# A change to a kernel

A Trainium2 kernel in raw Bass. Each change is traced through the code before it is run; then its result is given, and at the end why.

## The inputs

From the reference program:

~~~python
kernel_name = 'mk_gnn_resnorm_d2_gnn_r16_2f83c0'
~~~

The reference program's inputs, by name, type and shape:

~~~text
x: float32 [2500, 128]
src: int32 [82500]
dst: int32 [82500]
edge_attr_100: float32 [82500, 100]
edge_weight: float32 [82500]
L0_gnn_mlp_w1: float32 [6, 100, 128]
L0_gnn_mlp_b1: float32 [6, 128]
L0_gnn_mlp_w2: float32 [6, 128, 128]
L0_gnn_mlp_b2: float32 [6, 128]
L0_gnn_conv_w1: float32 [6, 128, 128]
L0_gnn_conv_w2: float32 [6, 128, 128]
L0_gnn_conv_b2: float32 [6, 128]
L0_gnn_lin_w: float32 [6, 128, 128]
L0_gnn_lin_b: float32 [6, 128]
L1_gnn_W1: float32 [3, 128, 128]
L1_gnn_b1: float32 [3, 128]
L1_gnn_W2: float32 [3, 128, 128]
L1_gnn_b2: float32 [3, 128]
L1_gnn_eps: float32 [3]
~~~

## The kernel

This version passes the check below. Parts that the changes do not touch are left out, as marked.

~~~python
import concourse.bass as bass
from concourse import mybir
from contextlib import ExitStack
import math
P = 128
N = 2500
E = 82500
F = 128
G = 100
L0 = 6
L1 = 3
TPG = 4
GE = TPG * P
M = 4
# ... lines 15 to 30 left out
BG = -(-REAL // (L0 * NIT))
BT = BG * TPG
NG = BG * L0 * NIT
# ... lines 34 to 40 left out
WIN, PWIN = 32, 128
KMAX = N // WIN + 1
CH = 512
NCH = -(-N // CH)
NP = NCH * CH
START_MAX = N
NCOL = N + WIN
AGG = N + PWIN
NB = NP // P
# ... lines 50 to 55 left out
EARLY_FROM = 2 * CH
# ... lines 57 to 64 left out
LN_EPS = 1e-5
# ... lines 66 to 76 left out
def gnn_program(nc, xT_d, srcc_d, dst_d, plan_d, ew_d, attr_d, rec_d, edge_w_d, b2_d, first_w_d, node_w_d, gin_w_d,
                ident_d, iota_d, out_d):
    f32, i32, bf16, i16 = mybir.dt.float32, mybir.dt.int32, mybir.dt.bfloat16, mybir.dt.int16
    ACT, ALU, AX = mybir.ActivationFunctionType, mybir.AluOpType, mybir.AxisListType
# ... lines 81 to 85 left out
    with ExitStack() as ctx:
# ... lines 87 to 90 left out
        def sem(name):
            return ctx.enter_context(nc.semaphore(name))
        def slot_sems(name, n=M):
            return [sem(f"{name}{i}") for i in range(n)]
        hT = sb("hT", [P, NP])
        aggT = sb("aggT", [P, AGG])
        ident_lane = sb("ident_lane", [P, P + 1])
        ident, lane = ident_lane[:, 0:P], ident_lane[:, P:P + 1]
        mean_mat = sb("mean_mat", [P, P])
        ones_row = sb("ones_row", [1, P])
        iota = sb("iota", [P, NB * WIN + 1], i16)
        half_col = sb("half_col", [P, 1])
        half_pi = sb("half_pi", [P, 1])
        eps_col = sb("eps_col", [P, 1])
        early_now = sb("early_now", [P, NIT], i32)
        slack = sb("slack", [P, 1])
        sorted_dst = sb("sorted_dst", [P, 1])
# ... lines 108 to 113 stand in the diff
        eps1 = sb("eps1", [P, 1])
        rel = sb("rel", [P, NG * TPG])
        cut = sb("cut", [P, NG * TPG])
        base_f = sb("base_f", [P, NG])
        base_i = sb("base_i", [P, NG], i32)
# ... lines 119 to 133 left out
        counts = sb("counts", [P, NB + 1, NCOL], bf16)
        src_all = sb("src_all", [P, NG * TPG], i32)
        scratch = counts[:, :, :].rearrange("p b n -> p (b n)").bitcast(f32)
# ... lines 137 to 139 left out
        TABLES, ALL = (4 * TPG + 5) * NG, (NB + 1) * NCOL // 2
# ... lines 141 to 166 left out
        pair_hot = sb("pair_hot", [P, 2, NB * WIN], bf16)
        upper = low_hot[:, 0, :]
        dst_hot = sb("dst_hot", [P, 2, TPG, WIN], bf16)
        ones_mat = sb("ones_mat", [P, P], bf16)
# ... lines 171 to 176 left out
        most_edges = sb("most_edges", [P, NCH + 1])
# ... lines 178 to 181 left out
        xT = buffers[:, 0:NCH, :].rearrange("p c n -> p (c n)")
# ... lines 183 to 185 left out
        src_f, block_f, limits = (spare[:, spare_at + i * RT:spare_at + i * RT + n] for i, n in
                                  enumerate((RT, RT, BLOCKS + 1)))
# ... lines 188 to 190 left out
        stage = rows[:, 0:NCH, :]
# ... lines 192 to 200 left out
        xc = sb("xc", [P, 2, GE])
        first_w = xc[:, 1, 0:F]
        ex_msg = sb("ex_msg", [P, 4, GE])
        ex, msg = ex_msg[:, 0:2, :], ex_msg[:, 2:4, :]
        stage_one, step_one = ex[:, 0, :], ex[:, 1, :]
        hid = sb("hid", [P, 3, GE])
        lg = msg
# ... lines 208 to 211 left out
        lo = ex_msg[:, :, :].rearrange("p b n -> p (b n)").bitcast(bf16)[:, 0:NP]
        hi, mid, lo = parts = [hi_mid[:, 0, :], hi_mid[:, 1, :], lo]
        ps_h, ps_w, (ps_a, ps_g) = (psum(name, 2) for name in ("ps_h", "ps_w", "ps_a"))
        ps_turn = [ps_a, ps_g]
        ps_rank = ps_h + ps_w + ps_turn
# ... lines 217 to 222 stand in the diff
        ends_reduced, cosine_done, ready = sem("ends_reduced"), sem("cosine_done"), sem("ready")
        length_set, rec_in, perm_clear = sem("length_set"), sem("rec_in"), sem("perm_clear")
        buckets_set, rank_sum, rank_used = sem("buckets_set"), sem("rank_sum"), sem("rank_used")
        rec_set, scattered, pends_set, pends_reduced = (sem(s) for s in
            ("rec_set", "scattered", "pends_set", "pends_reduced"))
# ... lines 228 to 253 left out
        proj_done, proj_copied = sem("proj_done"), sem("proj_copied")
        n_prod1, n_clamp, n_exp, n_act, n_ssp, n_prod2 = (sem(s) for s in
            ("n_prod1", "n_clamp", "n_exp", "n_act", "n_ssp", "n_prod2"))
        turned, staged, rest_done = sem("turned"), sem("staged"), sem("rest_done")
# ... lines 258 to 265 stand in the diff
            ("each_idx", "each_rows", "each_hot", "each_agg", "each_add", "each_slice"))
        table_blocks = [bass.AP(tensor=t.tensor, offset=0, ap=[[F, P], [BLK * F, BLOCKS], [1, F]]) for t in table_d]
        table_rows = [t.rearrange("(c j p) f -> c p j f", j=CH // P, p=P) for t in table_d]
        def load_starts(engine, starts, first, most):
# ... lines 270 to 326 left out
        def nodes_in(c):
            return min(CH, N - c * CH)
        def col(t, c):
            return t[:, c * CH:(c + 1) * CH]
# ... lines 331 to 337 left out
        def _(sp):
# ... lines 339 to 343 left out
            sp.dma_start(hT[:, :], xT_d).then_inc(first_in, 16)
            sp.dma_start(plan, plan_d).then_inc(plan_in, 16)
            def edge_weights(layer):
                sp.dma_start(edge_w[:, :], edge_w_d[bass.ds(layer, 1)].rearrange("a p t -> (a p) t")
# ... lines 348 to 361 left out
            def store_turned(g):
                sp.wait_ge(perm_kept, g + 1)
                sp.dma_start(attrp_d[g], ex[0:G1, g % 2, :]).then_inc(perm_stored[g % 2], 16)
# ... lines 365 to 412 left out
            sp.wait_ge(add_done[(U - 1) % M], L0 * (K * (NIT * J)) + PRIME)
            sp.dma_start(xT, xT_d).then_inc(x_in, 16)
            sp.wait_ge(node_w_in, 16 * (L0 + 1))
            sp.wait_ge(proj_done, (L0 + 1) * NCH)
# ... lines 417 to 421 left out
        def _(pool):
# ... lines 423 to 425 left out
            pool.memset(ones_mat[:, :], 1.0).then_inc(consts_set, 1)
            pool.memset(mean_mat[:, :], 1.0 / F).then_inc(consts_set, 1)
            pool.memset(eps_col[:, :], LN_EPS).then_inc(consts_set, 1)
            pool.memset(ex[:, :, :], 0.0).then_inc(consts_set, 1)
# ... lines 430 to 468 left out
            with pool.If(most > COUNT_MAX):
                with pool.Fori(0, L1) as g:
                    pool.wait_ge(table_in, g * (16 * NCH) + (L0 + 2) * (16 * NCH))
# ... lines 472 to 483 left out
        def _(pe):
# ... lines 485 to 488 left out
            def project(d, c, m, copied):
                pe.wait_ge(proj_copied, copied)
                for j in range(CH // P):
                    mm = pe.matmul(ps_t[d % 2][:, j * P:(j + 1) * P], hT[:, c * CH + j * P:c * CH + (j + 1) * P],
                                   m, start=True, stop=True)
                mm.then_inc(proj_done, 1)
# ... lines 495 to 508 left out
            for g in range(NP_GROUPS):
# ... lines 510 to 516 left out
                for t in range(TPG):
                    mm = pe.matmul(ps_w[g % 2][:, t * P:(t + 1) * P], xc[:, g % 2, t * P:(t + 1) * P], ident,
                                   start=True, stop=True)
                mm.then_inc(perm_turned, 1)
            pe.wait_ge(perm_kept, NP_GROUPS)
            K = load_passes(pe)
            def select_rows(uses, it, u, layer):
# ... lines 524 to 528 left out
                for t in range(TPG):
                    mm = pe.matmul(ps_g[:, t * F:(t + 1) * F], select[:, u // M % 2, t * P:(t + 1) * P],
                                   table[:, bass.ds(starts[t], F)], start=True, stop=True)
                mm.then_inc(select_done, 1)
            def second_product(uses, it, u, layer):
# ... lines 534 to 537 left out
                for t in range(TPG):
                    mm = pe.matmul(ps_w[u % 2][:, t * F:(t + 1) * F], hid[:, u % 2, t * P:(t + 1) * P],
                                   edge_w[:, EW_W2:EW_W2 + F], start=False, stop=(t == TPG - 1), skip_group_check=True)
                mm.then_inc(mm2_done[u % M], 1)
            def aggregate(uses, u):
# ... lines 543 to 546 left out
                for t in range(TPG):
                    if permuted(u):
                        mm = pe.matmul(ps_a[:, t * PWIN:(t + 1) * PWIN], msg[:, u % 2, t * F:(t + 1) * F], phot[:, t, :],
                                       start=True, stop=True)
                    else:
                        mm = pe.matmul(ps_a[:, 0:WIN], msg[:, u % 2, t * F:(t + 1) * F], hot[:, u % M * TPG + t, :],
                                       start=(t == 0), stop=(t == TPG - 1))
                mm.then_inc(agg_done[u % M], 1)
            def count_tile(uses, q):
# ... lines 556 to 563 left out
                pe.matmul(ps_c[t * WIN:(t + 1) * WIN, NB * WIN:(NB + 1) * WIN], ones_mat[:, 0:WIN], dst_hot[:, j % 2, t, :],
                          start=False, stop=(t == TPG - 1), skip_group_check=True).then_inc(tile_counted[t], 1)
            def chunk_prod1(start, done):
                pe.wait_ge(proj_copied, done + (NCH + 1))
                pe.matmul(ps_t[0], node_w[:, NW_CW2:NW_CW2 + F], aggT[:, bass.ds(start, CH)],
                          start=True, stop=True).then_inc(n_prod1, 1)
            def chunk_prod2(done):
                pe.wait_ge(n_ssp, done)
                pe.matmul(ps_t[1], node_w[:, NW_LIN:NW_LIN + F], step_one, start=True, stop=True
                          ).then_inc(n_prod2, 1)
            def chunk_project(done):
                pe.wait_ge(h_done, done)
                for j in range(CH // P):
                    mm = pe.matmul(ps_t[0][:, j * P:(j + 1) * P], step_one[:, j * P:(j + 1) * P],
                                   node_w[:, NW_NEXT:NW_NEXT + F], start=True, stop=True)
                mm.then_inc(proj_done, 1)
            def prime(layer):
                pe.wait_ge(edge_w_in, layer * 32 + 32)
                pe.wait_ge(b1_set, layer + 1)
                pe.wait_ge(h_kept, layer * NCH + 1)
                for j in range(2):
                    for t in range(TPG):
                        mm = pe.matmul(ps_w[j][:, t * F:(t + 1) * F], ones_row[:, :], b2_row[:, :], start=(t == 0),
                                       stop=(t == TPG - 1), skip_group_check=True)
                mm.then_inc(primed, 1)
            def late_chunks(layer, first):
                pe.wait_ge(node_w_in, layer * 16 + 16)
                pe.wait_ge(add_done[(U - 1) % M], (layer + 1) * (K * (NIT * J)) + PRIME)
                for c in range(first, NCH + 2):
                    if c < NCH:
                        if c >= first + 2:
                            pe.wait_ge(n_ssp, layer * NCH + c - 1)
                        pe.matmul(ps_h[c % 2][:, :], node_w[:, NW_CW2:NW_CW2 + F], col(aggT, ORDER[c]),
                                  start=True, stop=True).then_inc(n_prod1, 1)
                    d = c - 1
                    if first <= d < NCH:
                        pe.wait_ge(n_ssp, layer * NCH + d + 1)
                        if d >= first + 2:
                            pe.wait_ge(h_done, layer * NCH + d - 1)
                        pe.matmul(ps_w[d % 2][:, :], node_w[:, NW_LIN:NW_LIN + F], hid[:, d % 2, :],
                                  start=True, stop=True).then_inc(n_prod2, 1)
                    d = c - 2
                    if d >= first:
                        pe.wait_ge(h_done, layer * NCH + d + 1)
                        project(d, ORDER[d], node_w[:, NW_NEXT:NW_NEXT + F], layer * NCH + NCH + d + 1)
            pe.wait_ge(early_set, 1)
            with pe.Fori(0, L0) as layer:
                prime(layer)
                with pe.Fori(0, K) as k:
                    with pe.Fori(0, NIT) as it:
                        uses = Uses(pe, layer * (K * NIT) + k * NIT + it).ready(-1, -5)
                        early_step = load_early(pe, it)
                        for i in range(U):
                            uses.wait_attr(i)
                            uses.wait(ssp_done, i - 2)
                            pe.matmul(ps_h[i % 2][:, :], edge_w[0:G1, EW_W1:EW_W1 + F], attr[:, i % AS, :],
# ... lines 620 to 635 left out
                            if i == 0:
                                with pe.If(early_step > 0):
# ... lines 638 to 641 left out
                                    chunk_prod1(pe.snap(early * CH + (EARLY_FROM - CH)), layer * NCH + early)
# ... lines 643 to 646 left out
                    for i in range(U, U + 4):
                        if i - 2 < U:
                            second_product(uses, NIT - 1, i - 2, layer)
                        aggregate(uses, i - 4)
                with pe.If(load_early(pe, NIT - 1) > 0):
# ... lines 652 to 678 stand in the diff
                if c >= 2:
                    pe.wait_ge(n_act, (g + L0) * NCH + c - 1)
                pe.matmul(ps_h[c % 2][:, :], gin_w[:, GW_W1:GW_W1 + F], xc[:, c % 2, :],
                          start=True, stop=True).then_inc(n_prod1, 1)
            def gin_prod2(g, c):
                pe.wait_ge(n_act, (g + L0) * NCH + c + 1)
                if c >= 2:
                    pe.wait_ge(h_done, (g + L0) * NCH + c - 1)
                pe.matmul(ps_w[c % 2][:, :], gin_w[:, GW_W2:GW_W2 + F], hid[:, c % 2, :],
                          start=True, stop=True).then_inc(n_prod2, 1)
            def turn(g, c):
                if c >= 2 or not isinstance(g, int):
                    pe.wait_ge(staged, g * NCH + c - 1)
                for j in range(CH // P):
                    mm = pe.matmul(ps_turn[c % 2][:, j * P:(j + 1) * P], hT[:, c * CH + j * P:c * CH + (j + 1) * P],
                                   ident[:, :], start=True, stop=True)
                mm.then_inc(turned, 1)
            def sums(g, c, r, blocks):
                for b in blocks:
                    first, last = (r, b) == (0, 0), (r, b) == (2, NB - 1)
                    if c == 0 and b % (CH // P) == 0:
                        pe.wait_ge((hi_done, mid_done, lo_done)[r], g * NCH + b // (CH // P) + 1)
                    if first:
                        pe.wait_ge(agg_in, g * NCH + c + 1)
                    mm = pe.matmul(ps_t[c % 2][:, 0:nodes_in(c)], parts[r][:, b * P:(b + 1) * P],
                                   counts[:, b, c * CH:c * CH + nodes_in(c)], start=first, stop=last)
                    if last:
                        mm.then_inc(agg_sum, 1)
            most = load_most_edges(pe)
            with pe.If(most > COUNT_MAX):
                with pe.Fori(0, L1) as g:
                    for c in range(NCH):
                        pe.wait_ge(ln_done, NCH)
                        pe.wait_ge(h_done, g * NCH + L0 * NCH)
                        project(c, c, ident[:, :], g * NCH + (L0 + 1) * NCH + c + 1)
# ... lines 714 to 726 left out
            with pe.Else():
                for c in range(NCH - 1):
                    pe.wait_ge(ln_done, c + 1)
                    turn(0, c)
                pe.wait_ge(ln_done, NCH)
                with pe.Fori(0, L1) as g:
                    early, late = range(0, NB - CH // P), range(NB - CH // P, NB)
                    sums(g, 0, 0, early)
                    pe.wait_ge(h_done, (g + L0) * NCH)
# ... lines 736 to 739 left out
                    sums(g, 0, 2, range(NB))
                    for c in range(1, NCH + 1):
                        if c < NCH:
                            sums(g, c, 0, range(NB))
# ... lines 744 to 746 left out
                        if c < NCH:
                            sums(g, c, 1, range(NB))
                        gin_prod2(g, c - 1)
                        if c < NCH:
                            sums(g, c, 2, range(NB // 2))
# ... lines 752 to 764 stand in the diff
        def _(act):
            act.preload_act_table_set("natural_log_exp_and_others")
            act.sem_inc(proj_copied, 2)
            for s in log_done + seeded + [picked_done]:
                act.sem_inc(s, PRIME)
            def store(rows_of_chunk, c, copies, half):
                def to(table):
                    act.wait_ge(proj_copied, copies + 2)
# ... lines 773 to 781 left out
            def project(table, d, c, half):
                act.wait_ge(proj_done, table * NCH + d + 1)
                act.copy(stage[:, c, :], ps_t[d % 2]).then_inc(proj_copied, 1)
                store(stage[:, c, :], c, table * NCH + d + 1, half)
# ... lines 786 to 792 left out
            for g in range(NP_GROUPS):
# ... lines 794 to 796 left out
                act.copy(ex[0:REC, g % 2, :], ps_h[g % 2][0:REC, :])
                act.copy(msg[:, g % 2, :], ps_w[g % 2][:, :]).then_inc(perm_kept, 1)
# ... lines 799 to 804 left out
            def chunk_store(c, done, half):
                act.wait_ge(proj_done, done + NCH)
                act.wait_ge(table_in, (done + (NCH - 1)) * 16)
                act.copy(stage_one, ps_t[0]).then_inc(proj_copied, 1)
                store(stage_one, c, done + NCH, half)
            def keep_picked(uses, v):
                uses.wait_permuted(select_done, v)
                uses.wait(msg_done, v - M)
                act.copy(picked, ps_g[:, :]).then_inc(picked_done, 1)
            def seed(uses, v):
                uses.wait(msg_done, v - 2)
                act.copy(ps_w[v % 2][:, :].rearrange("p (t f) -> p t f", f=F),
                         seed_rows[:, :].unsqueeze(1).broadcast_to([P, TPG, F])).then_inc(seeded[v % M], 1)
            def late_chunks(layer, first, next_half):
                for c in range(first, NCH + 2):
                    if c < NCH:
                        act.wait_ge(n_clamp, layer * NCH + c + 1)
                        act.activation(xc[:, c % 2, :], xc[:, c % 2, :], ACT.Exp).then_inc(n_exp, 1)
                        act.wait_ge(n_exp, layer * NCH + c + 1)
                        act.activation(lg[:, c % 2, :], xc[:, c % 2, :], ACT.Ln, bias=half_col[:, :], scale=0.5
# ... lines 825 to 828 left out
            with act.Fori(0, L0) as layer:
                next_half = act.snap((layer + 1) & 1)
                act.wait_ge(primed, layer + 1)
                act.copy(seed_rows[:, :], ps_w[0][:, 0:F]).then_inc(seed_kept, 1)
                act.wait_ge(seed_kept, layer + 1)
                with act.Fori(0, K) as k:
                    with act.Fori(0, NIT) as it:
# ... lines 836 to 838 left out
                        for u in range(U):
# ... lines 840 to 842 left out
                            if u == 3:
                                with act.If(early_step > 0):
                                    early = load_early(act, it, 1)
                                    chunk_store(act.snap(early + (EARLY_FROM // CH - 1)), layer * NCH + early, next_half)
                            uses.wait(mm1_done, u)
                            act.activation(xc[:, u % 2, :], ps_h[u % 2][:, :], ACT.Exp).then_inc(exp_done, 1)
                            uses.wait_step(exp_done, u)
                            act.activation(xc[:, u % 2, :], xc[:, u % 2, :], ACT.Ln, bias=half_col[:, :]
# ... lines 851 to 870 left out
                act.wait_ge(proj_done, layer * NCH + 2 * NCH)
                act.wait_ge(h_kept, layer * NCH + NCH + 1)
                act.dma_start(node_w[:, :], node_w_d[bass.ds(layer + 1, 1)].rearrange("a p t -> (a p) t")
                              ).then_inc(node_w_in, 16)
            act.wait_ge(table_in, (L0 + 1) * NCH * 16)
            def layer_norm(r):
                for c in range(NCH + 3):
                    if c < NCH:
# ... lines 879 to 885 stand in the diff
                        if d >= 2:
                            act.wait_ge(ln_done, r * NCH + d - 1)
                        act.activation(ex[:, d % 2, :], ps_w[d % 2][:, :], ACT.Ln, bias=eps_col[:, :]
                                       ).then_inc(ln_log, 1)
                        act.wait_ge(ln_log, r * NCH + d + 1)
                        act.activation(ex[:, d % 2, :], ex[:, d % 2, :], ACT.Exp, scale=-0.5).then_inc(ln_inv, 1)
                    if c >= 3 and r == 0:
                        act.wait_ge(ln_done, c - 2)
                        act.copy(col(xT, c - 3), col(hT, c - 3)).then_inc(ln_keep, 1)
            layer_norm(0)
            def gin_relu(g, c):
                act.wait_ge(n_prod1, (g + L0) * NCH + c + 1)
                if c >= 2:
                    act.wait_ge(n_prod2, (g + L0) * NCH + c - 1)
                act.activation(hid[:, c % 2, :], ps_h[c % 2][:, :], ACT.Relu,
                               bias=gin_w[:, GW_B1:GW_B1 + 1]).then_inc(n_act, 1)
            def keep_turned(g, c):
# ... lines 903 to 905 left out
                act.copy(stage[:, c, :], ps_turn[c % 2][:, :]).then_inc(staged, 1)
# ... lines 907 to 909 left out
            with act.If(most > COUNT_MAX):
                with act.Fori(0, L1) as g:
                    for c in range(NCH):
                        project(g + (L0 + 1), c, c, 0)
# ... lines 914 to 917 left out
            with act.Else():
                for c in range(NCH - 1):
                    keep_turned(0, c)
                with act.Fori(0, L1) as g:
                    for c in range(NCH + 1):
                        if c == NCH - 1:
                            act.wait_ge(turned, g * NCH + NCH)
                            act.copy(stage[:, c, :], ps_turn[c % 2][:, :]).then_inc(staged, 1)
                        if c < NCH:
                            act.wait_ge(agg_sum, g * NCH + 1)
                            act.wait_ge(staged, g * NCH + c + 1)
                            act.copy(col(hi, c), stage[:, c, :]).then_inc(hi_done, 1)
                        if c >= 1:
                            act.wait_ge(rest_done, g * NCH + c)
                            act.copy(col(mid, c - 1), stage[:, c - 1, :]).then_inc(mid_done, 1)
                    for c in range(NCH + 1):
# ... lines 934 to 937 left out
                        if c < NCH:
                            if c >= 2:
                                keep_turned(g + 1, c - 2)
                            act.wait_ge(agg_sum, g * NCH + c + 2)
                            act.copy(aggT[:, c * CH:c * CH + nodes_in(c)], ps_t[c % 2][:, 0:nodes_in(c)]
                                     ).then_inc(agg_in, 1)
                    keep_turned(g + 1, NCH - 2)
# ... lines 945 to 951 stand in the diff
                              stage[:, c, 0:full * F].rearrange("p (j f) -> p j f", f=F)).then_inc(out_done, 16)
                rest = min(N - c * CH, CH) - full * P
                if rest:
                    act.dma_start(out_d[c * CH + full * P:N, :], stage[0:rest, c, full * F:(full + 1) * F]
# ... lines 956 to 958 left out
        def _(dve):
# ... lines 960 to 965 left out
            dve.sem_inc(h_kept, 1)
# ... lines 967 to 973 left out
            dve.tensor_reduce(base_f[:, :], grouped, AX.X, ALU.min)
            steps.did(dve.tensor_reduce(ends[:, 1, :], grouped, AX.X, ALU.max))
            steps.sync()
            dve.tensor_scalar(ends[:, 0, :], base_f[:, :], -1.0, None, ALU.mult).then_inc(ends_set, 1)
            def prepare_edge_weights(layer):
                dve.wait_ge(edge_w_in, layer * 32 + 32)
                b1 = edge_w[ONES_ROW:ONES_ROW + 1, EW_W1:EW_W1 + F]
# ... lines 981 to 988 left out
            dve.tensor_scalar(limits, iota[:, 0:BLOCKS + 1], float(BLK), None, ALU.mult)
# ... lines 990 to 995 left out
            dve.tensor_tensor(bucket3, above3[:, 0:BLOCKS, :], above3[:, 1:BLOCKS + 1, :], ALU.subtract
                              ).then_inc(buckets_set, 1)
            steps.did(dve.tensor_reduce(block_f, above3[:, 1:BLOCKS, :].rearrange("p b t -> p t b"), AX.X, ALU.add))
# ... lines 999 to 1001 left out
            steps.did(dve.scalar_tensor_tensor(out=len_raw, in0=len_raw, scalar=CUTOFF, in1=len_mask,
                                               op0=ALU.is_le, op1=ALU.mult))
            for c, (first, end) in enumerate(RANK_CHUNKS):
# ... lines 1005 to 1013 left out
            steps.did(dve.tensor_tensor(bucket_size, bucket_end[:, 1:BLOCKS + 1], bucket_end[:, 0:BLOCKS], ALU.subtract))
# ... lines 1015 to 1023 left out
            steps.did(dve.tensor_tensor(tile_start, tiles_end, bucket_tiles, ALU.subtract))
            steps.sync()
            steps.did(dve.scalar_tensor_tensor(out=bucket_shift, in0=tile_start, scalar=float(P),
                                               in1=bucket_end[:, 0:BLOCKS], op0=ALU.mult, op1=ALU.subtract))
# ... lines 1028 to 1030 left out
            for c, (first, end) in enumerate(RANK_CHUNKS):
                i = c + len(RANK_CHUNKS)
                dve.wait_ge(rank_sum, i + 1)
                dve.tensor_tensor(running[:, first * RT:end * RT], running[:, first * RT:end * RT],
                                  ps_rank[i % len(ps_rank)][:, 0:(end - first) * RT], ALU.subtract).then_inc(rank_used, 1)
            dve.wait_ge(rank_used, 2 * len(RANK_CHUNKS))
            steps.did(dve.tensor_tensor(running3, running3, bucket3, ALU.mult))
# ... lines 1038 to 1103 left out
            dve.scalar_tensor_tensor(out=pends[:, PT:2 * PT], in0=dst_read, scalar=0.0, in1=pbase_f[:, :],
                                     op0=ALU.is_gt, op1=ALU.mult).then_inc(pends_set, 1)
# ... lines 1106 to 1144 left out
            def weigh(uses, u):
                uses.wait_permuted(hot_equal, u)
                dve.tensor_tensor(hot[:, :, :], hot[:, :, :], windows_of(cut_now, use_of(u % U) * TPG, (M - 1) * TPG)[1],
                                  ALU.mult).then_inc(hot_done, 1)
# ... lines 1149 to 1165 left out
            def message(uses, turn, it, u):
# ... lines 1167 to 1174 left out
                dve.tensor_tensor(msg[:, u % 2, :], ps_w[u % 2][:, :], gathered, ALU.mult).then_inc(msg_done[u % M], 1)
# ... lines 1176 to 1179 left out
            def window_starts(turn):
                dve.tensor_scalar(win_now[:, :], iota[:, 0:WIN], shift[:, :], None, ALU.add).then_inc(win_set, 1)
                dve.tensor_scalar(pshift[:, :], shift[:, :], float(PWIN // WIN), None, ALU.mult).then_inc(win_set, 1)
# ... lines 1183 to 1191 left out
            def count_slices_now(b, n):
# ... lines 1193 to 1197 left out
                dve.tensor_scalar(rel_in, rel_count[:, :], win_now[:, 0:1], None, ALU.subtract).then_inc(count_slices, 1)
# ... lines 1199 to 1205 left out
                dve.tensor_tensor(pair_count[:, :], pair_count[:, :], inside, ALU.mult).then_inc(count_slices, 1)
# ... lines 1207 to 1239 left out
            def chunk_h(start, done):
                dve.wait_ge(n_prod2, done)
                dve.wait_ge(h_kept, done)
                for out, signal in ((step_one, h_done), (hT[:, bass.ds(start, CH)], h_kept)):
                    dve.scalar_tensor_tensor(out=out, in0=ps_t[1], scalar=node_w[:, NW_LB:NW_LB + 1],
                                             in1=hT[:, bass.ds(start, CH)], op0=ALU.add, op1=ALU.add
                                             ).then_inc(signal, 1)
            def after_edges(layer):
                with dve.If(layer < L0 - 1):
                    prepare_edge_weights(layer + 1)
            def late_chunks(layer, first):
                for c in range(first, NCH + 2):
                    if c < NCH:
                        dve.wait_ge(n_prod1, layer * NCH + c + 1)
                        dve.tensor_scalar(xc[:, c % 2, :], ps_h[c % 2][:, :], node_w[:, NW_CB2:NW_CB2 + 1],
                                          XCLAMP, ALU.add, ALU.min).then_inc(n_clamp, 1)
                    if first + 1 <= c <= NCH:
                        d = c - 1
                        dve.wait_ge(n_act, layer * NCH + d + 1)
                        dve.scalar_tensor_tensor(out=hid[:, d % 2, :], in0=ps_h[d % 2][:, :], scalar=cb2_ln2[:, :],
                                                 in1=lg[:, d % 2, :], op0=ALU.add, op1=ALU.max).then_inc(n_ssp, 1)
                    if c >= first + 2:
                        d = c - 2
                        h = col(hT, ORDER[d])
                        dve.wait_ge(n_prod2, layer * NCH + d + 1)
                        dve.scalar_tensor_tensor(out=h, in0=ps_w[d % 2][:, :], scalar=node_w[:, NW_LB:NW_LB + 1], in1=h,
                                                 op0=ALU.add, op1=ALU.add).then_inc(h_done, 1)
                dve.sem_inc(h_kept, NCH - first)
            with dve.Fori(0, L0) as layer:
# ... lines 1269 to 1272 left out
                with dve.Fori(0, K) as k:
# ... lines 1274 to 1277 left out
                    with dve.Fori(0, NIT) as it:
# ... lines 1279 to 1284 left out
                        for i in range(U):
# ... lines 1286 to 1296 left out
                            dve.scalar_tensor_tensor(out=hid[:, i % 2, :], in0=xc[:, i % 2, :], scalar=LOG_MAX,
                                                     in1=ps_h[i % 2][:, :], op0=ALU.min, op1=ALU.max
# ... lines 1299 to 1305 left out
                            if i == 2:
                                with dve.If(early_step > 0):
                                    early = load_early(dve, it, 1)
                                    chunk_h(dve.snap(early * CH + (EARLY_FROM - CH)), layer * NCH + early)
# ... lines 1310 to 1324 left out
                    late_chunks(layer, EARLY)
                with dve.Else():
                    late_chunks(layer, 0)
                after_edges(layer)
# ... lines 1329 to 1369 stand in the diff
                dve.tensor_scalar(eps1[:, :], gin_w[:, GW_EPS:GW_EPS + 1], 1.0, None, ALU.add).then_inc(eps1_set, 1)
            def gin_z(g, c):
                dve.wait_ge(eps1_set, g + 1)
                dve.wait_ge(agg_in, g * NCH + c + 3)
                if c >= 2:
                    dve.wait_ge(n_prod1, (g + L0) * NCH + c - 1)
                dve.scalar_tensor_tensor(out=xc[:, c % 2, :], in0=col(hT, c), scalar=eps1[:, :],
                                         in1=col(aggT, c), op0=ALU.mult, op1=ALU.add).then_inc(z_done, 1)
            def gin_h(g, c):
                dve.wait_ge(n_prod2, (g + L0) * NCH + c + 1)
                dve.tensor_scalar(col(hT, c), ps_w[c % 2][:, :], gin_w[:, GW_B2:GW_B2 + 1], None, ALU.add
                                  ).then_inc(h_done, 1)
            most = load_most_edges(dve)
            with dve.If(most > COUNT_MAX):
                with dve.Fori(0, L1) as g:
                    set_eps1(g)
                    dve.memset(aggT[:, :], 0.0).then_inc(agg_clear, 1)
                    clear_shift(g + L0)
                    with dve.Fori(0, K) as k:
                        dve.wait_ge(eps1_set, g + 1)
                        dve.wait_ge(agg_clear, g + (L0 + 1))
                        dve.wait_ge(shift_set, g + (L0 + 1))
                        window_starts((g + L0) * K + k)
                        with dve.Fori(0, EACH) as t:
                            n = dve.snap(g * (K * EACH) + k * EACH + t)
                            start = dve.value_load(base_i[0:1, bass.ds(t >> 2, 1)], min_val=0, max_val=START_MAX)
                            window_ready((g + L0) * K + k)
# ... lines 1397 to 1409 left out
                    dve.wait_ge(h_done, (g + L0 + 1) * NCH)
                    dve.sem_inc(gin_w_free, 1)
            with dve.Else():
                with dve.Fori(0, L1) as g:
                    for c in range(NCH + 1):
                        if c < NCH:
                            dve.wait_ge(hi_done, g * NCH + c + 1)
                            dve.tensor_tensor(stage[:, c, :], stage[:, c, :], col(hi, c), ALU.subtract
                                              ).then_inc(rest_done, 1)
                        if c >= 1:
                            dve.wait_ge(mid_done, g * NCH + c)
                            dve.tensor_tensor(col(lo, c - 1), stage[:, c - 1, :],
                                              col(mid, c - 1), ALU.subtract).then_inc(lo_done, 1)
                    set_eps1(g)
                    for c in range(NCH):
                        gin_z(g, c)
# ... lines 1426 to 1432 stand in the diff
           L1_gnn_W1, L1_gnn_b1, L1_gnn_W2, L1_gnn_b2, L1_gnn_eps):
    import numpy as np
    import concourse.bacc as bacc
    from concourse.bass_utils import run_bass_kernel_spmd
# ... lines 1437 to 1442 left out
    xT = np.ascontiguousarray(padded(arr(x), NP).T)
# ... lines 1444 to 1452 left out
    for c, it in enumerate(EARLY_AT):
        plan[:, FIRST + it * (J * (M - 1)) + use_of(-ADD_LAG):NG] = EARLY_FROM + (c + 1) * CH
        plan[:, NG + it] = c + 1
    w1 = np.zeros((L0, P, F), np.float32)
# ... lines 1457 to 1459 left out
    edge_w = np.concatenate([w1, arr(L0_gnn_mlp_w2)], axis=2)
    first_w = np.ascontiguousarray(arr(L0_gnn_conv_w1)[0])
    next_w = np.roll(arr(L0_gnn_conv_w1), -1, axis=0)
    edge_w = np.concatenate([edge_w, edge_w[:1]])
# ... lines 1464 to 1468 left out
    eps = np.ascontiguousarray(np.broadcast_to(arr(L1_gnn_eps)[:, None, None], (L1, P, 1)))
    gin_w = np.concatenate([arr(L1_gnn_W1), arr(L1_gnn_W2), arr(L1_gnn_b1)[:, :, None],
                            arr(L1_gnn_b2)[:, :, None], eps], axis=2)
    ident = np.concatenate([np.eye(P, dtype=np.float32), np.arange(P, dtype=np.float32)[:, None]], axis=1)
    iota = np.ascontiguousarray(np.broadcast_to(np.arange(NB * WIN + 1, dtype=np.int16), (P, NB * WIN + 1)))
    nc = bacc.Bacc("TRN2", target_bir_lowering=False, num_devices=1)
    arrays, args = {}, []
    for name, a in (("xT", xT), ("src", src_c), ("dst", dst_c), ("plan", plan), ("edge_len", ew_c), ("attr", attr), ("rec", rec),
                    ("edge_w", edge_w), ("b2_row", b2_row), ("first_w", first_w), ("node_w", node_w), ("gin_w", gin_w),
                    ("ident", ident), ("iota", iota)):
# ... lines 1479 to 1483 left out
~~~

## The check

Each version is built for the chip and then run in the instruction-level simulator with its race detector on. The run must end, and the outputs must be finite and agree with the reference within bounds. A version can fail by a data race, a semaphore race, a deadlock, NaN or inf, wrong values, a read of memory that it has not written, or a refusal by the build. The simulator fills memory that was never written with NaN and refuses most reads of bytes that still belong to an earlier tile.

## Change 1, to the kernel above

~~~diff
--- before.py
+++ after.py
@@ -108,6 +108,7 @@
         edge_w = sb("edge_w", [P, EW_N])
         b2_row = sb("b2_row", [1, F])
         seed_rows = sb("seed_rows", [P, F])
+        centring = edge_w[:, 0:P]
         node_w = sb("node_w", [P, NW_N])
         cb2_ln2 = sb("cb2_ln2", [P, 1])
         gin_w = node_w[:, 0:GW_N]
@@ -217,6 +218,7 @@
         ps_pair = ctx.enter_context(nc.psum_tensor("ps_pair", [P, 1024], f32))
         ps_t = [ps_pair[:, 0:512], ps_pair[:, 512:1024]]
         ps_c = ps_pair[:, 0:(NB + 1) * WIN]
+        ps_dev = [t[:, :] for t in ps_h] + ps_t
         dst_in, first_in, plan_in, consts_in, consts_set = (sem(s) for s in
             ("dst_in", "first_in", "plan_in", "consts_in", "consts_set"))
         pre, ends_set, bases_set = sem("pre"), sem("ends_set"), sem("bases_set")
@@ -258,8 +260,9 @@
         out_prod, out_copied = sem("out_prod"), sem("out_copied")
         x_in, h_kept = sem("x_in"), sem("h_kept")
         h_done, agg_clear, z_done = sem("h_done"), sem("agg_clear"), sem("z_done")
-        ln_sum, ln_mean, ln_dev, ln_sq, ln_var, ln_newton, ln_log, ln_inv, ln_done, ln_keep = (sem(s) for s in
-            ("ln_sum", "ln_mean", "ln_dev", "ln_sq", "ln_var", "ln_newton", "ln_log", "ln_inv", "ln_done", "ln_keep"))
+        centring_set = sem("centring_set")
+        ln_dev, ln_sq, ln_var, ln_newton, ln_log, ln_inv, ln_done, ln_keep = (sem(s) for s in
+            ("ln_dev", "ln_sq", "ln_var", "ln_newton", "ln_log", "ln_inv", "ln_done", "ln_keep"))
         out_done = sem("out_done")
         gate = sem("gate")
         each_idx, each_rows, each_hot, each_agg, each_add, each_slice = (sem(s) for s in
@@ -652,27 +655,39 @@
                     late_chunks(layer, EARLY)
                 with pe.Else():
                     late_chunks(layer, 0)
-            def layer_norm(r):
-                for c in range(NCH + 1):
-                    if c < NCH:
-                        pe.wait_ge(ln_sum, r * NCH + c + 1)
-                        if c >= 2:
-                            pe.wait_ge(ln_dev, r * NCH + c - 1)
-                        pe.matmul(ps_h[c % 2][:, :], mean_mat[:, :], col(hT, c), start=True, stop=True
-                                  ).then_inc(ln_mean, 1)
-                    if c >= 1:
-                        d = c - 1
-                        pe.wait_ge(ln_sq, r * NCH + d + 1)
-                        if d >= 2:
-                            pe.wait_ge(ln_done, r * NCH + d - 1)
-                        pe.matmul(ps_w[d % 2][:, :], mean_mat[:, :], lg[:, d % 2, :], start=True, stop=True
-                                  ).then_inc(ln_var, 1)
-            pe.wait_ge(proj_copied, (L0 + 1) * NCH + 2)
-            for c in range(NCH):
+            def centre(r, c):
+                pe.wait_ge(h_done, (r * L1 + L0) * NCH - (NCH - 1 - c) * r)
+                if c >= len(ps_dev):
+                    pe.wait_ge(ln_done, r * NCH + c + 1 - len(ps_dev))
+                pe.matmul(ps_dev[c % len(ps_dev)], centring, col(hT, c), start=True, stop=False)
+                pe.matmul(ps_dev[c % len(ps_dev)], centring, col(xT, c), start=False, stop=True).then_inc(ln_dev, 1)
+            def variance(r, c):
+                pe.wait_ge(ln_sq, r * NCH + c + 1)
+                if r:
+                    pe.wait_ge(h_done, (r * L1 + L0) * NCH)
+                if c >= 2:
+                    pe.wait_ge(ln_done, r * NCH + c - 1)
+                pe.matmul(ps_w[c % 2][:, :], mean_mat[:, :], lg[:, c % 2, :], start=True, stop=True).then_inc(ln_var, 1)
+            def sum_counts(c):
                 if c >= 2:
                     pe.wait_ge(total_seen, c - 1)
-                pe.matmul(ps_t[c % 2][:, 0:nodes_in(c)], ones_mat[:, :], counts[:, NB, c * CH:c * CH + nodes_in(c)],
+                pe.matmul(ps_turn[c % 2][:, 0:nodes_in(c)], ones_mat[:, :], counts[:, NB, c * CH:c * CH + nodes_in(c)],
                           start=True, stop=True).then_inc(total_summed, 1)
+            def layer_norm(r):
+                centre(r, 0)
+                centre(r, 1)
+                if r == 0:
+                    sum_counts(0)
+                    sum_counts(1)
+                for c in range(NCH):
+                    variance(r, c)
+                    for n in ((2, 3), (4,))[c] if r == 0 and c < 2 else ():
+                        sum_counts(n)
+                    if c + 2 < NCH:
+                        centre(r, c + 2)
+            pe.wait_ge(x_in, 16)
+            pe.wait_ge(centring_set, 1)
+            pe.wait_ge(proj_copied, (L0 + 1) * NCH + 2)
             layer_norm(0)
             def gin_prod1(g, c):
                 pe.wait_ge(z_done, g * NCH + c + 1)
@@ -752,13 +767,14 @@
                             pe.wait_ge(h_done, (g + L0) * NCH + c)
                             turn(g + 1, c - 1)
                             sums(g, c, 2, range(NB // 2, NB))
+            pe.wait_ge(ln_keep, NCH)
             layer_norm(1)
             for c in range(NCH):
                 pe.wait_ge(ln_done, NCH + c + 1)
                 if c >= 2:
                     pe.wait_ge(out_copied, c - 1)
                 for j in range(CH // P):
-                    mm = pe.matmul(ps_t[c % 2][:, j * P:(j + 1) * P], hT[:, c * CH + j * P:c * CH + (j + 1) * P],
+                    mm = pe.matmul(ps_turn[c % 2][:, j * P:(j + 1) * P], hT[:, c * CH + j * P:c * CH + (j + 1) * P],
                                    ident[:, :], start=True, stop=True)
                 mm.then_inc(out_prod, 1)
         @block.scalar
@@ -879,7 +895,7 @@
                         act.wait_ge(ln_dev, r * NCH + c + 1)
                         if c >= 2:
                             act.wait_ge(ln_var, r * NCH + c - 1)
-                        act.activation(lg[:, c % 2, :], col(hT, c), ACT.Square).then_inc(ln_sq, 1)
+                        act.activation(lg[:, c % 2, :], ps_dev[c % len(ps_dev)], ACT.Square).then_inc(ln_sq, 1)
                     if 1 <= c <= NCH:
                         d = c - 1
                         act.wait_ge(ln_var, r * NCH + d + 1)
@@ -945,7 +961,7 @@
             layer_norm(1)
             for c in range(NCH):
                 act.wait_ge(out_prod, c + 1)
-                act.copy(stage[:, c, :], ps_t[c % 2]).then_inc(out_copied, 1)
+                act.copy(stage[:, c, :], ps_turn[c % 2][:, :]).then_inc(out_copied, 1)
                 act.wait_ge(out_copied, c + 1)
                 full = min((N - c * CH) // P, CH // P)
                 act.dma_start(out_d[c * CH:c * CH + full * P, :].rearrange("(j p) f -> p j f", p=P),
@@ -1329,41 +1345,29 @@
                 with dve.If(layer < L0 - 1):
                     dve.memset(aggT[:, :], 0.0).then_inc(agg_clear, 1)
             def layer_norm(r):
-                for c in range(NCH + 2):
-                    if c == 0:
-                        dve.tensor_tensor(col(hT, 0), col(hT, 0), col(xT, 0), ALU.add).then_inc(ln_sum, 1)
-                    if c + 1 < NCH:
-                        dve.tensor_tensor(col(hT, c + 1), col(hT, c + 1), col(xT, c + 1), ALU.add).then_inc(ln_sum, 1)
-                    if c < NCH:
-                        dve.wait_ge(ln_mean, r * NCH + c + 1)
-                        dve.tensor_tensor(col(hT, c), col(hT, c), ps_h[c % 2][:, :], ALU.subtract
-                                          ).then_inc(ln_dev, 1)
-                    if c >= 2:
-                        d = c - 2
-                        dve.wait_ge(ln_inv, r * NCH + d + 1)
-                        y, v, step = ex[:, d % 2, :], ps_w[d % 2][:, :], xc[:, d % 2, :]
-                        for n, (out, in0, scalar, op, other) in enumerate((
-                                (step, v, LN_EPS, ALU.add, y),
-                                (step, step, -0.5, ALU.mult, y),
-                                (step, step, 1.5, ALU.add, y))):
-                            if n:
-                                dve.wait_ge(ln_newton, (r * NCH + d) * 3 + n)
-                            dve.scalar_tensor_tensor(out=out, in0=in0, scalar=scalar, in1=other, op0=op, op1=ALU.mult
-                                                     ).then_inc(ln_newton, 1)
-                        dve.wait_ge(ln_newton, (r * NCH + d) * 3 + 3)
-                        dve.tensor_tensor(col(hT, d), col(hT, d), step, ALU.mult).then_inc(ln_done, 1)
+                for d in range(NCH):
+                    dve.wait_ge(ln_inv, r * NCH + d + 1)
+                    y, v, step = ex[:, d % 2, :], ps_w[d % 2][:, :], xc[:, d % 2, :]
+                    for n, (out, in0, scalar, op, other) in enumerate((
+                            (step, v, LN_EPS, ALU.add, y),
+                            (step, step, -0.5, ALU.mult, y),
+                            (step, step, 1.5, ALU.add, y))):
+                        if n:
+                            dve.wait_ge(ln_newton, (r * NCH + d) * 3 + n)
+                        dve.scalar_tensor_tensor(out=out, in0=in0, scalar=scalar, in1=other, op0=op, op1=ALU.mult
+                                                 ).then_inc(ln_newton, 1)
+                    dve.wait_ge(ln_newton, (r * NCH + d) * 3 + 3)
+                    dve.tensor_tensor(col(hT, d), ps_dev[d % len(ps_dev)], step, ALU.mult).then_inc(ln_done, 1)
+            dve.tensor_tensor(centring, ident, mean_mat[:, :], ALU.subtract).then_inc(centring_set, 1)
             for c in range(NCH):
                 dve.wait_ge(total_summed, c + 1)
-                dve.tensor_reduce(most_edges[:, c:c + 1], ps_t[c % 2][:, 0:nodes_in(c)], AX.X, ALU.max
+                dve.tensor_reduce(most_edges[:, c:c + 1], ps_turn[c % 2][:, 0:nodes_in(c)], AX.X, ALU.max
                                   ).then_inc(total_seen, 1)
             dve.wait_ge(total_seen, NCH)
             steps.did(dve.tensor_reduce(most_edges[:, NCH:NCH + 1], most_edges[:, 0:NCH], AX.X, ALU.max))
             steps.sync()
             dve.tensor_scalar(most_edges_i[:, :], most_edges[:, NCH:NCH + 1], 1.0 / WIN, float(COUNT_MAX + 1), ALU.mult,
                               ALU.min).then_inc(counts_ready, 1)
-            dve.wait_ge(x_in, 16)
-            dve.wait_ge(h_kept, L0 * NCH + 1)
-            dve.wait_ge(proj_done, (L0 + 1) * NCH)
             layer_norm(0)
             def set_eps1(g):
                 dve.wait_ge(gin_w_in, g * 16 + 16)
@@ -1426,7 +1430,6 @@
                         gin_h(g, c)
                     dve.wait_ge(h_done, (g + L0 + 1) * NCH)
                     dve.sem_inc(gin_w_free, 1)
-            dve.wait_ge(ln_keep, NCH)
             layer_norm(1)
 def kernel(x, src, dst, edge_attr_100, edge_weight, L0_gnn_mlp_w1, L0_gnn_mlp_b1, L0_gnn_mlp_w2, L0_gnn_mlp_b2,
            L0_gnn_conv_w1, L0_gnn_conv_w2, L0_gnn_conv_b2, L0_gnn_lin_w, L0_gnn_lin_b,
~~~

### Trace

1. The hunks in order.
 - `centring = edge_w[:, 0:P]`: a new name over the first 128 columns of the edge weights.
 - `ps_dev`: four PSUM slots, ps_h[0], ps_h[1], ps_t[0], ps_t[1].
 - Semaphores: `centring_set` added; `ln_sum` and `ln_mean` dropped.
 - PE: `centre`, `variance`, `sum_counts` and a new `layer_norm`; count totals move from ps_t to ps_turn; new waits on x_in, centring_set, h_done and ln_keep.
 - PE output turn: ps_t becomes ps_turn.
 - ACT: Square reads `ps_dev`; the output copy reads ps_turn.
 - DVE: residual add and mean subtraction removed; the last product reads `ps_dev`; a `centring` write is added; waits on x_in, h_kept, proj_done and ln_keep are removed.

2. Arithmetic. NCH = ceil(2500/512) = 5 and NP = 2560. `centring` is I − (1/F)·ones, which is symmetric, so a matmul with it as stationary operand gives h minus the mean over features. Two matmuls, on hT with `start=True, stop=False` and on xT with `start=False, stop=True`, give the centred h + x in one bank. They are adjacent on PE, so no other group opens in that bank between them. The values are right.

3. Operand legality. Square takes a PSUM input and writes SBUF. The final DVE product has one PSUM tensor and one SBUF tensor, within the Trainium skill's PSUM limit of one PSUM tensor input for VectorE. Both inputs of the `centring` op are full-partition SBUF tiles starting at partition 0. Legal.

4. ps_dev reuse. Chunks 0 to 3 take slots 0 to 3; chunk 4 takes slot 0 after `pe.wait_ge(ln_done, r * NCH + c + 1 - len(ps_dev))`, that is 1 for r=0 and 6 for r=1. ln_done 1 is the DVE product that last reads slot 0, and ACT's Square on that slot precedes it through ln_sq, ln_var, ln_inv. At r=0 ps_t is free after proj_copied 37, and ps_h after h_done 30. At r=1 gin_prod2 waited n_act for ps_h, and z_done covers agg_in for ps_t. Closed.

5. Does PE deadlock at r=0? centre(0), centre(1), sums 0 and 1; variance(0) needs ln_sq 1, which needs only ln_dev 1. Sums 2 and 3 need total_seen 1 and 2, which DVE gives right after the `centring` write. centre(2); variance(1); sum 4; centre(3); variance(2) needs ln_done 1. DVE reaches layer_norm after total_summed 5, already issued. centre(4) also needs ln_done 1. ACT at c=2 waits ln_var 1, at c=3 ln_var 2, at c=4 ln_var 3; each is met before PE needs the matching ln_sq. The last trip, variance(4), needs ln_done 4 and ln_sq 5. No cycle.

6. Does r=1 read finished data? centre(1,0) waits h_done 45 − 4 = 41, and centre(1,4) waits 45. Six layers give 30 and three GIN layers 15, so 41 + c is exactly gin_h(2,c). variance waits 45 before taking ps_w. xT is kept by ACT at r=0 and covered by `pe.wait_ge(ln_keep, NCH)`. Closed.

7. The removed `dve.wait_ge(h_kept, L0 * NCH + 1)`: early chunks write hT with h_kept, while PE now waits h_done 30. The late chunks' h_done increments come from later DVE instructions. VectorE's queue is strict FIFO by the Trainium skill (PSUM page), and increments attached to engine instructions fire on completion. The kernel's prologue uses the same order: base_f is written without an increment, and the next reduction's `steps.did` covers it. The later h_done therefore follows the early hT write. The removed proj_done wait is replaced by PE order before ln_dev.

8. ps_turn. The ps_turn[0] totals of chunk 4 are read by DVE before its layer_norm, and turn(0,0) waits ln_done 1, so that reuse is ordered. At the end, keep_turned on ACT precedes its layer_norm(1), hence ln_inv and ln_done 6, which the output turn waits for. Later chunks wait out_copied. Closed.

9. The new write `dve.tensor_tensor(centring, ident, mean_mat[:, :], ALU.subtract)`. Question: who else touches edge_w columns 0 to 127? PE's last readers are the mm1 products of layer 5. DVE's last late_chunks waits n_prod2 from PE, issued after them, so PE reads are ordered ahead.

10. Another writer is SP: `sp.dma_start(edge_w[:, :], edge_w_d[bass.ds(layer, 1)]...`, a full-tile load. The host builds six layers and then does `edge_w = np.concatenate([edge_w, edge_w[:1]])`, giving seven rows. A seventh row serves a load at index 6, the unguarded look-ahead of layer 5. The calling loop is left out, but the padding has that purpose, as the same roll-ahead appears in ACT's `node_w_d[bass.ds(layer + 1, 1)]`.

11. Who waits for that load? `edge_w_in` is awaited as `layer * 32 + 32`: by PE in prime(layer) for layer 0 to 5, at most 192; by DVE in prepare_edge_weights(layer + 1), only under `dve.If(layer < L0 - 1)`, so again at most 192. The seventh load ends at 224. No printed line waits for 224. Before this change no printed access touched edge_w after layer 5.

12. Could another chain cover it? The load has to follow layer 5's last reads of edge_w, so earlier attribute or row loads do not order it. SP's x_in follows add_done, and PE waits on it, but DVE's write no longer waits x_in at all. DVE's preceding late-chunk waits come from PE and ACT, which do not await the load either. So the DMA write and the DVE write on edge_w[:, 0:128] are unordered.

13. Consequence. The load is likely to land during the late chunks in time, so values would probably be right, but two writes to the same SBUF bytes have no ordering semaphore, which the detector reports. The remaining accesses (xc, lg, ex) are ordered through ln_inv, ln_var and ln_done.

14. Weighing. PSUM reuse, semaphore counts and arithmetic close. The one open place is the reuse of edge_w beneath the unawaited look-ahead load. It depends on the left-out SP loop issuing index 6, which the seventh row supports. The forecast is a data race at the `centring` write.

Verdict before the run: it fails with a data race (chance of passing: 30 in 100).

### Result

The version passed the check. It also gave the right result on a Trainium2 chip.

## Why change 1 passed

A near version failed with a data race:

~~~text
PsumBankConflict: PSUM bank conflict (core 0): DVE READ(ps_pair) and the earlier PE WRITE(ps_pair) both use PSUM bank 7, partitions 0-31, and nothing orders them: the earlier instruction is PE instruction #13743 and engine DVE is only synchronized with PE instructions through #13734.
Prior Instruction I-7340 :  PE Matmult out=[dt.float32@ps_pair_set+896:[[1024, 128], [1, 128]]] in=[dt.float32@ident_lane_set:[[129, 128], [1, 128]], dt.float32@hT_set+896:[[2560, 128], [1, 128]]] start_tensor_calc=True stop_tensor_calc=True tile_size=(128, 128) tile_position=(0, 0)  update:S[out_prod]++1
[cut]
~~~

From that version to this one:

~~~diff
--- before.py
+++ after.py
@@ -775,5 +775,5 @@
                     pe.wait_ge(out_copied, c - 1)
                 for j in range(CH // P):
-                    mm = pe.matmul(ps_t[c % 2][:, j * P:(j + 1) * P], hT[:, c * CH + j * P:c * CH + (j + 1) * P],
+                    mm = pe.matmul(ps_turn[c % 2][:, j * P:(j + 1) * P], hT[:, c * CH + j * P:c * CH + (j + 1) * P],
                                    ident[:, :], start=True, stop=True)
                 mm.then_inc(out_prod, 1)
@@ -962,5 +962,5 @@
             for c in range(NCH):
                 act.wait_ge(out_prod, c + 1)
-                act.copy(stage[:, c, :], ps_t[c % 2]).then_inc(out_copied, 1)
+                act.copy(stage[:, c, :], ps_turn[c % 2][:, :]).then_inc(out_copied, 1)
                 act.wait_ge(out_copied, c + 1)
                 full = min((N - c * CH) // P, CH // P)
~~~

The easiest place to break was the output turn. `ps_dev = [t[:, :] for t in ps_h] + ps_t` keeps centred chunks 2 and 3 in ps_t until DVE's `dve.tensor_tensor(col(hT, d), ps_dev[d % len(ps_dev)], step, ALU.mult)` reads them. In layer_norm(1) those reads raise ln_done to 8 and 9. Output turn c itself waits only `pe.wait_ge(ln_done, NCH + c + 1)`: 6 for chunk 0, 7 for chunk 1. Earlier in PE's order, variance(1, 4) has already waited for ln_done 5 + 4 - 1 = 8, so both turns start after 8.

With ps_t as target, chunk 1 would write ps_t[1] after 8, while chunk 3's read ends at 9. The near version's message shows this: the PE write at ps_pair offset 896, from hT offset 896, is chunk 1, j = 3 (512 + 384), and it updates out_prod. The message does not print the DVE instruction, but chunk 3's product is the only DVE read of ps_t[1] in layer_norm(1). Chunk 0 against chunk 2 has no such gap: chunk 2's read raises ln_done to 8, which variance(1, 4) has waited for.

`ps_turn[c % 2]` keeps the output out of all four slots. Its last ACT reads precede layer_norm(1), hence ln_inv and ln_done 6; later chunks wait out_copied. The rule comes from the message, and the Trainium skill's PSUM page agrees: two engines on one bank and quadrant must be ordered.

The trace in hindsight. Step 10 went wrong: "the unguarded look-ahead of layer 5". It inferred an issued, unguarded DMA from `edge_w = np.concatenate([edge_w, edge_w[:1]])`. A padded row shows that index 6 exists in DRAM, not that a load of it runs unordered. Steps 11 to 13 built 224 and a race on that. The printed waits stop at 192, and `with dve.If(layer < L0 - 1):` guards DVE's own look-ahead; no printed line issues the seventh load. The passing run reports no race at `centring`; whether that load is absent or ordered cannot be read from the printed lines. The second writer was therefore never established.

Step 8 reached the right buffer and its closure holds, but it never asked why the output left ps_t. Setting 8, the highest ln_done that PE has waited for before output chunk 1, beside ln_done 9 would have shown that. Step 5 misread one wait: variance(4) at r=0 needs ln_done 3 (c - 1), not 4; its finding of no cycle still holds. Step 7 holds: strict FIFO with increments on completion carries it, and the prologue is only a precedent for that order.

To carry over. When a PSUM pair becomes a longer-lived ring, compare the highest value that each later writer's engine has waited for, earlier waits included, with the increment of the last ring read in that bank. Do not count a host-side padding row as an issued DMA without a printed line that issues it.
